# A change to a kernel

A Trainium2 kernel in raw Bass. Each change is traced through the code before it is run; then its result is given, and at the end why.

## The inputs

From the reference program:

~~~python
kernel_name = 'mk_xattn_ffn_d2_seqx_r8_c159d5'
~~~

The reference program's inputs, by name, type and shape:

~~~text
x: float32 [32, 64, 512]
ctx_4096: float32 [32, 64, 512]
mask_BxSxS2_ff1: float32 [32, 64, 64]
mask_1x1xSxS2_ff0: float32 [1, 1, 64, 64]
L0_xattn_wq: float32 [512, 4096]
L0_xattn_wk: float32 [512, 1024]
L0_xattn_wv: float32 [512, 1024]
L0_xattn_wo: float32 [4096, 512]
L0_ffn_qweight_gu: uint32 [64, 2752]
L0_ffn_qzeros_gu: uint32 [4, 344]
L0_ffn_scales_gu: float32 [4, 2752]
L0_ffn_g_idx_gu: int32 [512]
L0_ffn_qweight_down: uint32 [172, 512]
L0_ffn_qzeros_down: uint32 [10, 64]
L0_ffn_scales_down: float32 [10, 512]
L0_ffn_g_idx_down: int32 [1376]
L1_xattn_q_proj_w: float32 [4096, 512]
L1_xattn_k_proj_w: float32 [1024, 512]
L1_xattn_v_proj_w: float32 [1024, 512]
L1_xattn_o_proj_w: float32 [512, 4096]
L1_xattn_q_norm_w: float32 [128]
L1_xattn_k_norm_w: float32 [128]
L1_ffn_Wq: float32 [64, 512]
L1_ffn_Wr: float32 [48, 64]
L1_ffn_aux_keys: float32 [128, 64]
L1_ffn_aux_values: float32 [128, 512]
L1_ffn_Wvd: float32 [32, 512]
L1_ffn_Wvu: float32 [512, 32]
L1_ffn_Wu1: float32 [128, 512]
L1_ffn_bu1: float32 [128]
L1_ffn_Wu2: float32 [1, 128]
L1_ffn_bu2: float32 [1]
L1_ffn_gate_w1: float32 []
L1_ffn_gate_bias: float32 []
L1_ffn_log_rel: float32 [128]
~~~

## The kernel

This version passes the check below. Parts that the changes do not touch are left out, as marked.

~~~python
from contextlib import ExitStack
import numpy as np
import concourse.bass as bass
from concourse import mybir
F32 = mybir.dt.float32
F16 = mybir.dt.float16
BF16 = mybir.dt.bfloat16
U32 = mybir.dt.uint32
I32 = mybir.dt.int32
U8 = mybir.dt.uint8
ALU = mybir.AluOpType
ACTF = mybir.ActivationFunctionType
AX = mybir.AxisListType.X
RMAX = bass.bass_isa.ReduceOp.max
NB, SQ, D = 32, 64, 512
T = NB * SQ
NH, NKV, DH = 32, 8, 128
KT = D // 128
TC = 512
NC = T // TC
# ... lines 21 to 53 left out
def build(nc, din, out):
    ctx = ExitStack()
    with ctx:
# ... lines 57 to 63 left out
        PE, ACT, DVE, POOL, SP = Queue(), Queue(), Queue(), Queue(), Queue()
# ... lines 65 to 71 left out
            ACT.wait(*w)
            return ACT.put(lambda e: e.activation(o, i, f, **kw), sem)
        def tt(o, a, b, op, sem=None, w=(), q=None):
            q = q or DVE
            q.wait(*w)
            return q.put(lambda e: e.tensor_tensor(o, a, b, op), sem)
        def ts(o, a, s1, s2, op0, op1, sem=None, w=(), q=None):
            q = q or DVE
            q.wait(*w)
            if op1 is None:
                return q.put(lambda e: e.tensor_scalar(o, a, s1, None, op0), sem)
            return q.put(lambda e: e.tensor_scalar(o, a, s1, s2, op0, op1), sem)
        def stt(o, a, s, b, op0, op1, sem=None, w=()):
            DVE.wait(*w)
            return DVE.put(lambda e: e.scalar_tensor_tensor(o, a, s, b, op0, op1), sem)
        def red(o, i, op, sem=None, w=(), absv=False):
            DVE.wait(*w)
            if absv:
                return DVE.put(lambda e: e.tensor_reduce(o, i, AX, op, apply_absolute_value=True), sem)
            return DVE.put(lambda e: e.tensor_reduce(o, i, AX, op), sem)
        def recip(o, i, sem=None, w=()):
            DVE.wait(*w)
            return DVE.put(lambda e: e.reciprocal(o, i), sem)
        def fill(o, v, sem=None, w=(), q=None):
            q = q or DVE
            q.wait(*w)
            return q.put(lambda e: e.memset(o, v), sem)
        def dma(o, i, sem, w=(), q=None):
            q = q or SP
            q.wait(*w)
            return q.put(lambda e: e.dma_start(o, i), sem, 16)
        def allmax(o, i, sem, w=()):
            POOL.wait(*w)
            return POOL.put(lambda e: e.partition_all_reduce(o, i, 128, RMAX), sem)
        X = sb("X", [128, T // 128, D], F32)
        CTB = sb("CTB", [128, 4096 * NC], F16)
        XTB = sb("XTB", [128, 4096 * NC], F16)
        WB = [sb(f"WB{i}", [128, 10240], F16) for i in range(2)]
        STG = sb("STG", [128, 4096], F32)
        AR = sb("AR", [128, 11776], F32)
        LNB = sb("LNB", [128, 2, D], F32)
        CST = sb("CST", [128, 516], F32)
        SHC = sb("SHC", [128, 1], U32)
        SML = sb("SML", [128, 256], F32)
        ONEB = sb("ONEB", [128, 2], BF16)
        PB = [ctx.enter_context(nc.psum_tensor(f"PB{i}", [128, 512], F32)) for i in range(8)]
        def parts(buf):
            return [[buf[:, (2 * c + n) * 2048:(2 * c + n + 1) * 2048].rearrange("p (k t) -> p k t", k=KT)
                     for c in range(NC)] for n in range(2)]
        CT, XT = parts(CTB), parts(XTB)
        IDN = CST[:, 0:128]
        COST, SINT = CST[:, 128:192], CST[:, 192:256]
        COSK, SINK = CST[:, 256:384], CST[:, 384:512]
        IDXG, IDXD = CST[:, 512:513], CST[:, 513:514]
        ONEF = CST[:, 514:515]
        small = [0]
        def sm(n):
            a = small[0]
            small[0] += n
            assert small[0] <= 256
            return SML[:, a:a + n]
        arena = [0]
        def view(words, dt, **dims):
            a = arena[0]
            arena[0] += words
            assert arena[0] <= 11776, arena[0]
            v = AR[:, a:a + words]
            return v if dt == F32 else v.bitcast(dt)
        def wset(i):
            w = WB[i]
            q = [w[:, n * 2048:(n + 1) * 2048].rearrange("p (k n) -> p k n", k=4) for n in range(2)]
            kv = [w[:, 4096 + n * 1024:4096 + (n + 1) * 1024].rearrange("p (k n) -> p k n", k=4) for n in range(2)]
            o = [w[:, 6144 + n * 2048:6144 + (n + 1) * 2048].rearrange("p (k n) -> p k n", k=4) for n in range(2)]
            return q, kv, o
        WSET = [wset(0), wset(1)]
        bank_free = [()] * 8
        class Ring:
            def __init__(self, banks):
                self.banks, self.n = banks, 0
            def take(self):
                i = self.banks[self.n % len(self.banks)]
                self.n += 1
                PE.wait(*bank_free[i])
                return i, PB[i]
            def release(self, i, *marks):
                bank_free[i] = marks
        ring = Ring(list(range(8)))
        c_cst = dma(CST[:, :], din["const_f"], S("cst"))
        c_sh = dma(SHC[:, :], din["const_u"], S("cst2"))
        XM = [None] * 16
        xv = din["x"].rearrange("(t p) d -> p t d", p=128)
        def load_x(c):
            m = dma(X[:, 4 * c:4 * c + 4, :], xv[:, 4 * c:4 * c + 4, :], S(f"x{c}"))
            for t in range(4):
                XM[4 * c + t] = m
        c_one = fill(ONEB[:, :], 1.0, S("one"))
        NRM = sm(4)
        def norm_scale(p, r, am, mark, mul=1.0):
            a = allmax(NRM[:, 0:1], am, S("ns_all"), [mark] + norm_scale.last)
            a = ts(NRM[:, 1:2], NRM[:, 0:1], 2.0 ** -100, 2.0 ** 100, ALU.max, ALU.min, S("ns"), [a])
            a = ts(NRM[:, 2:3].bitcast(U32), NRM[:, 1:2].bitcast(U32), 0x7F800000, None, ALU.bitwise_and, None,
                   S("ns"), [a])
            a = ts(p, NRM[:, 2:3], mul, None, ALU.mult, None, S("ns"), [a])
            b = recip(r, p, S("ns"), [a])
            norm_scale.last = [b]
            return b
        norm_scale.last = []
        class Stage:
            free = [()] * 8
            n = 0
            area = [STG[:, 0:2048], STG[:, 2048:4096]] + \
                [b[:, 4096 * c:4096 * c + 4096].bitcast(F32) for c in (2, 3) for b in (XTB, CTB)] + \
                [AR[:, 3072:5120], AR[:, 8704:10752]]
        def stage(i=None):
            if i is None:
                i = Stage.n % 2
                Stage.n += 1
            SP.wait(*Stage.free[i])
            return i, Stage.area[i]
        def finish(steps):
            for _ in steps:
                pass
        def chain(*gens):
            for g in gens:
                yield from g
        CTP, CTR, AMX = sm(4), sm(4), sm(2)
        CT_ready = [None] * NC
        CT_used = [[] for _ in range(NC)]
        CT_scaled = [None] * NC
        am_free = [(), ()]
        def ctx_steps(c, q=None):
            i, st = stage()
            m = dma(st.rearrange("p (k t) -> p k t", k=4),
                    din["ctxT"].rearrange("(k p) t -> p k t", p=128)[:, :, c * TC:(c + 1) * TC], S(f"stg{i}"))
            yield
            a = red(AMX[:, 1:2], st, ALU.max, S("amx"), [m] + list(am_free[1]), absv=True)
            yield
            b = norm_scale(CTP[:, c:c + 1], CTR[:, c:c + 1], AMX[:, 1:2], a)
            am_free[1] = [b]
            CT_scaled[c] = b
            hi, lo = [[CT[n][c][:, k, :] for k in range(KT)] for n in range(2)]
            src = [st[:, k * TC:(k + 1) * TC] for k in range(KT)]
            h = [act(hi[k], src[k], ACTF.Copy, S("ct_hi"), [b] + CT_used[c], scale=CTR[:, c:c + 1]) for k in range(KT)]
            if q is POOL:
                h = [act(src[k], src[k], ACTF.Copy, S("ct_hi"), [h[k]], scale=CTR[:, c:c + 1]) for k in range(KT)]
            for half in range(2):
                yield
                for k in (2 * half, 2 * half + 1):
                    if q is POOL:
                        l = tt(lo[k], src[k], hi[k], ALU.subtract, S("ct_lop"), [h[k]], q=POOL)
                    else:
                        l = stt(lo[k], src[k], CTR[:, c:c + 1], hi[k], ALU.mult, ALU.subtract, S("ct_lo"), [h[k], b])
            Stage.free[i] = CT_ready[c] = [h[-1], l]
        LNS, LNM, LNV, LNR, LNC = sm(24), sm(8), sm(4), sm(4), sm(4)
        ln_free = [[], []]
        XT_ready = [None] * NC
        XT_used = [[] for _ in range(NC)]
        c_half = fill(LNC[:, :], -0.5, S("one"))
        lns_free = [[]]
        def tile_stats(c, t):
            return DVE_bn(LNS[:, 6 * t:6 * t + 6], X[:, 4 * c + t, :], [XM[4 * c + t]] + lns_free[0])
        def ln_stats(c, todo=range(4)):
            for t in todo:
                a = tile_stats(c, t)
            a = (S("ln"), S("ln").count)
            for t in range(4):
# ... lines 238 to 246 left out
        def ln_steps(c):
            r = ln_stats(c)
            yield
            late = []
            for half in range(2):
                tiles, ns = (2 * half, 2 * half + 1), []
                for t in tiles:
                    ns.append(ts(LNB[:, t % 2, :], X[:, 4 * c + t, :], LNM[:, 2 * t:2 * t + 1], LNR[:, t:t + 1],
                                 ALU.subtract, ALU.mult, S("ln_x"), [r] + ln_free[t % 2]))
                lns_free[0] = [ns[-1]]
                for f in late:
                    f()
                late = []
                yield
                for t, n in zip(tiles, ns):
                    i, bank = ring.take()
                    for k in range(KT):
                        m = tp(bank[:, k * 128:(k + 1) * 128], LNB[:, t % 2, k * 128:(k + 1) * 128], IDN, S("ln_t"),
                               [n, c_cst])
                    ln_free[t % 2] = [m]
                    src = bank[:, :].rearrange("p (k t) -> p k t", k=4)
                    hi, lo = [XT[n][c][:, :, t * 128:(t + 1) * 128] for n in range(2)]
                    h = act(hi, src, ACTF.Copy, S("xt_hi"), [m] + XT_used[c])
                    def low(i=i, src=src, hi=hi, lo=lo, h=h):
                        l = tt(lo, src, hi, ALU.subtract, S("xt_lo"), [h])
                        ring.release(i, l)
                        XT_ready[c] = [h, l]
                    late.append(low)
                yield
            for f in late:
                f()
            yield
        QT = [view(1024, F16) for _ in range(2)]
        KTT = [view(256, F16) for _ in range(2)]
        V = [[view(256, F16).rearrange("p (t d) -> p t d", t=4) for _ in range(2)] for _ in range(2)]
        KF = view(512, F32).rearrange("p (t d) -> p t d", t=4)
        KR = view(512, F32).rearrange("p (t d) -> p t d", t=4)
        M1 = [view(512, F32) for _ in range(2)]
# ... lines 285 to 287 left out
        PT = [view(512, F16).rearrange("p (a b n) -> p a b n", a=2, b=4) for _ in range(2)]
        AT = [view(1024, F16).rearrange("p (h t) -> p h t", h=4) for _ in range(2)]
# ... lines 290 to 306 left out
        class G:
            w_used = [[], [], [], [], [], []]
# ... lines 309 to 322 left out
        def prep_steps(L, g, kind, place=None, q_lo=None):
# ... lines 324 to 358 left out
            used = G.w_used[par * 3 + kind]
# ... lines 360 to 382 left out
        G.co_used = [[], []]
        PWN = sm(4)
        def kv_proj(L, g, c, uv, co_ready, between):
# ... lines 386 to 390 left out
            for half in range(2):
                i, bank = ring.take()
                PE.wait(*ready)
                for t2 in range(2):
# ... lines 395 to 397 left out
                    for k in range(KT):
# ... lines 399 to 425 left out
            G.w_used[par * 3 + 1] = CT_used[c] = [m]
# ... lines 427 to 436 left out
        G.kss_used, G.wqk = [], []
# ... lines 438 to 446 left out
        def q_proj(L, g, c, h, marks):
# ... lines 448 to 452 left out
            for k in range(KT):
# ... lines 454 to 457 left out
            if h == 3:
                G.w_used[par * 3] = [m]
# ... lines 460 to 505 left out
        G.rsq_used = []
# ... lines 507 to 600 left out
        def wo_proj(L, g, c, halves, co_ready, between):
# ... lines 602 to 621 left out
            G.w_used[par * 3 + 2] = [m]
            G.co_used[par] = [a]
        def attention(L, units, during, early=lambda u: False, after_last=lambda t: None, in_first=lambda: None):
# ... lines 625 to 640 left out
            front(0, "kv", in_first)
# ... lines 642 to 652 left out
            for u, (g, c) in enumerate(units):
# ... lines 654 to 664 left out
                steps = during(u)
                q_steps = steps if early(u) else iter(())
# ... lines 667 to 673 left out
                else:
                    wo_proj(L, *waiting, lambda t: next(steps, None))
                    waiting = None
                pt = p_turn(ps)
                if not more:
                    next(steps, None)
                def between(t):
# ... lines 681 to 686 left out
                    next(steps, None)
# ... lines 688 to 692 left out
                if more:
                    next(steps, None)
                    front(u + 1, "qn")
                waiting = (g, c, pv(u % 2, pt + d["v"]), d["co"])
                finish(steps)
# ... lines 698 to 722 left out
        class F:
            tabs, gu_ready, d_ready = [], {}, {}
            gu_used, d_used, h_used, sg_free = [[], [], []], [[], [], []], [[], []], [[], []]
            last = []
        def tables_scales(kind):
# ... lines 728 to 732 left out
            f = fill(dst, 0.0, S("tab_z"), tab_used[kind](), q=POOL)
# ... lines 734 to 741 left out
            F.tabs.append(l)
            yield
        def tables_zeros(kind):
# ... lines 745 to 754 left out
            a = ts(dst, uz, 1.0, None, ALU.add, None, S("tab"), [a] + tab_used[kind]())
            Stage.free[0] = Stage.free[1] = [a]
            F.tabs.append(a)
            yield
        def tables_groups(kind):
# ... lines 760 to 768 left out
            a = ts(dst, gf, idx[0:64, :], None, ALU.is_equal, None, S("tab"), [a, c_cst] + tab_used[kind]())
            Stage.free[0] = Stage.free[1] = [a]
            F.tabs.append(a)
            yield
        def tables_factors():
# ... lines 774 to 776 left out
            F.tabs.append(b)
            yield
        tab_used = [lambda: G.w_used[0] + G.w_used[1], lambda: G.w_used[0] + G.w_used[1] + G.w_used[2]]
        def unpack(q, w, n, zp, sc, hi, lo, free, marks):
            a = ts(q.bitcast(U32), q.bitcast(U32), SHC[0:w, :], 15, ALU.logical_shift_right, ALU.bitwise_and, S("uq"), marks)
            iz, bz = ring.take()
            PE.wait(*F.tabs)
# ... lines 784 to 801 left out
        def dequant_load(s):
# ... lines 803 to 805 left out
            for k in range(KT):
# ... lines 807 to 818 left out
        def dequant(s, k):
            n = sum(step_tiles(s))
            i, q, m = Dq.gu
            cols = [slice(j * INTER + 256 * s, j * INTER + 256 * s + n) for j in range(2)]
            oh = OHG[:, k * 128:(k + 1) * 128]
            marks, last = unpack(q[:, k, :], 128, 2 * n,
                                 [(j * n, oh[0:4, :], ZPT[:, cols[j]]) for j in range(2)],
                                 [(j * n, oh, SCT[:, cols[j]]) for j in range(2)],
                                 GUW[place(s)][0][:, k, 0:2 * n], GUW[place(s)][1][:, k, 0:2 * n], F.gu_used[place(s)], [m, c_sh])
            F.gu_ready[s] = F.gu_ready.get(s, []) + marks
            if k == KT - 1:
                Stage.free[i] = marks
        def dequant_d(s, j):
# ... lines 832 to 834 left out
            marks, last = unpack(q[0:w, j, :], w, 512, [(0, OHD[0:10, f0:f0 + w], ZPD)], [(0, OHD[:, f0:f0 + w], SCD)],
                                 DW[place(s)][0][0:w, j, :], DW[place(s)][1][0:w, j, :], F.d_used[place(s)], [m, c_sh])
            F.d_ready[s] = F.d_ready.get(s, []) + marks
            if j == len(step_tiles(s)) - 1:
                Stage.free[i] = marks
            F.tab_used = [last]
        def ffn_up(s, c):
            n, hb = sum(step_tiles(s)), (4 * s + c) % 2
            hm = []
            for j, w in enumerate(step_tiles(s)):
                bk = []
                for half in range(2):
                    i, bank = ring.take()
                    PE.wait(*F.gu_ready[s], *XT_ready[c])
                    cols = slice(half * n + j * 128, half * n + j * 128 + w)
                    e = 0
                    for k in range(KT):
# ... lines 852 to 858 left out
                a = act(sg[0:w, :], bg[0:w, :], ACTF.Silu, S("silu"), [mg] + F.sg_free[j] + F.tabs, scale=PGU[0:w, :])
# ... lines 860 to 862 left out
                h = act(HB[hb][0][0:w, j, :], sg[0:w, :], ACTF.Copy, S("h_hi"), [b] + F.h_used[hb])
                l = tt(HB[hb][1][0:w, j, :], sg[0:w, :], HB[hb][0][0:w, j, :], ALU.subtract, S("h_lo"), [h], q=POOL)
                F.sg_free[j] = [l]
                hm += [h, l]
            F.gu_used[place(s)] = [mu]
            if s == 4:
                F.gu0_used = [mu]
            XT_used[c] = [mu]
            return hm
        def ffn_down(s, c, hm):
            hb = (4 * s + c) % 2
            tiles = step_tiles(s)
            for t in range(4):
                i, bank = ring.take()
                PE.wait(*F.d_ready[s], *hm)
                e, last = 0, 3 * len(tiles) - 1
                for j, w in enumerate(tiles):
                    for x, y in ((0, 0), (0, 1), (1, 0)):
                        m = mm(bank[:, :], HB[hb][x][0:w, j, t * 128:(t + 1) * 128], DW[place(s)][y][0:w, j, :],
                               e == 0, e == last, S("y") if e == last else None)
                        e += 1
                xs = X[:, 4 * c + t, :]
                a = stt(xs, bank[:, :], CY[:, :], xs, ALU.mult, ALU.add, S("x_add"), [m, XM[4 * c + t]] + F.tabs)
                ring.release(i, a)
                XM[4 * c + t] = a
            F.h_used[hb] = F.d_used[place(s)] = [m]
            if s == 4:
                F.gu0_used = F.gu0_used + [m]
            F.last = [m, a]
        def ffn(during):
            prev = None
            for s in range(6):
                for c in range(NC):
                    steps = during(s, c)
                    if s < 5 and c == 0:
                        dequant_load(s + 1)
                        dequant_load_d(s + 1)
                    next(steps, None)
                    hm = ffn_up(s, c)
                    next(steps, None)
                    if (s, c) == (5, 3):
                        yield
                    if prev:
                        ffn_down(*prev)
                    next(steps, None)
                    if s < 5:
                        if c < 2:
                            dequant(s + 1, 2 * c)
                            dequant(s + 1, 2 * c + 1)
                        elif c == 2:
                            for j in range(len(step_tiles(s + 1))):
                                dequant_d(s + 1, j)
                    prev = (s, c, hm)
                    finish(steps)
            ffn_down(*prev)
        def setup_l1():
            i, st = stage()
            m = dma(st[:, 0:128], din["qnw"].to_broadcast([128, 128]), S(f"stg{i}"))
            m = dma(st[:, 128:256], din["knw"].to_broadcast([128, 128]), S(f"stg{i}"))
            for half in range(2):
                mk = dma(MASK1[64 * half:64 * half + 64, :], din["mask1"], S("mask1"), G.kf_free)
            w = st[:, 256:384]
            a = tt(w, st[:, 0:128], st[:, 128:256], ALU.mult, S("l1"), [m])
            a = red(AMX[:, 0:1], w, ALU.max, S("amx"), [a] + list(am_free[0]), absv=True)
            b = norm_scale(PWN[:, 0:1], PWN[:, 1:2], AMX[:, 0:1], a)
            am_free[0] = [b]
            a = ts(WQK, w, PWN[:, 1:2], None, ALU.mult, None, S("l1"), [b] + G.kf_free)
            a = ts(PWN[:, 2:3], PWN[:, 0:1], ISQ, None, ALU.mult, None, S("l1"), [a])
            Stage.free[i] = [a]
            G.wqk = [a, mk]
        def some(steps, n):
            for _ in range(n):
                next(steps, None)
                yield
        def call(f, *a):
            f(*a)
            yield
        def in_turn(*gens):
            gens = list(gens)
            while gens:
                for g in list(gens):
                    try:
                        next(g)
                    except StopIteration:
# ... lines 947 to 956 stand in the diff
        wq2, wkv2, wo2 = [prep_steps(0, 2, k) for k in range(3)]
        def start0():
            ctx0, ln0, mask = ctx_steps(0), ln_steps(0), mask_steps(3)
            next(ctx0)
            next(wkv0)
            load_x(0)
            for steps in (wq0, wkv1, wq1, mask, wo0):
                next(steps, None)
            for c in range(1, NC):
                load_x(c)
            for steps in (ctx0, wkv0, ctx0, wkv0, ctx0):
                next(steps, None)
            finish(ctx0)
            finish(wkv0)
            def in_first():
                for steps in (ln0, wq0, ln0, wq0, ln0, wq0):
# ... lines 973 to 979 stand in the diff
            finish(wkv1)
            finish(mask)
            finish(wq1)
            G.at_used = Stage.free[7]
            finish(first)
        def during0(u):
            g, c = units0[u]
            if u < 8:
                if 1 <= u <= 4:
                    used, i = ((CT_used, 3), (XT_used, 2), (CT_used, 5), (XT_used, 4))[u - 1]
# ... lines 990 to 996 stand in the diff
                if u == 27:
                    return tables_scales(0)
                if u == 28:
                    return chain(tables_zeros(0), tables_groups(0))
                if u == 29:
# ... lines 1002 to 1016 stand in the diff
        wq_b, wkv_b, wo_b = [prep_steps(1, 1, k, None, POOL) for k in range(3)]
# ... lines 1018 to 1035 stand in the diff
                        return some(ln_b[0], 5)
                    return chain(ln_b[0], some(ln_b[1], 2))
            return iter(())
        wpos = [0]
        def tw(rows, words):
            o = wpos[0]
            wpos[0] += words
            assert wpos[0] <= 4096
            return STG[0:rows, o:o + words]
        WQM = tw(128, 256).rearrange("p (k n) -> p k n", k=4)
        WU1 = tw(128, 512).rearrange("p (k n) -> p k n", k=4)
        AVT = tw(128, 512).rearrange("p (k n) -> p k n", k=4)
        WVD = tw(128, 128).rearrange("p (k n) -> p k n", k=4)
        WRT, AKT = tw(64, 48), tw(64, 128)
        WVU, AV3 = tw(32, 512), tw(128, 512)
        T1T, RKT = tw(32, 128), tw(48, 128)
        WU2, BU1, LREL, BU2, GWT, GBT = tw(128, 2), tw(128, 1), tw(128, 128), tw(128, 1), tw(128, 1), tw(128, 1)
        ALL1 = tw(128, 128)
        M8, MX4, SM4, RC4 = tw(128, 32), tw(128, 4), tw(128, 4), tw(128, 4)
        LNS2, LNM2 = tw(128, 24), tw(128, 8)
        VAR, LGT, GATE = sm(16), sm(16), sm(16)
        TOT = sm(4)
        def tail_place(c):
            x, k = [b[:, c * 4096:(c + 1) * 4096].bitcast(F32) for b in (XTB, CTB)]
            return [x] + [k[:, n * 512:(n + 1) * 512] for n in range(4)] + [x[:, n * 512:(n + 1) * 512] for n in range(4)]
        class R4:
            ready = []
            q, u, rq, w = [None] * NC, [None] * NC, [None] * NC, [None] * NC
        def tail_loads():
            SP.wait(*Stage.free[0], *Stage.free[1])
            for dst, src in (
                (WQM, din["wqm"].rearrange("(k p) n -> p k n", p=128)),
                (WU1, din["wu1"].rearrange("(k p) n -> p k n", p=128)),
                (AVT, din["avT"].rearrange("(k p) n -> p k n", p=128)),
                (WVD, din["wvd"].rearrange("(k p) n -> p k n", p=128)),
                (WRT, din["wrT"]), (AKT, din["akT"]), (WVU, din["wvu"]),
                (WU2[:, 0:1], din["wu2"]), (BU1, din["bu1"]),
                (LREL, din["log_rel"].to_broadcast([128, NSLOT])),
                (BU2, din["bu2"].to_broadcast([128, 1])),
                (GWT, din["gate_w1"].to_broadcast([128, 1])),
                (GBT, din["gate_bias"].to_broadcast([128, 1])),
            ):
                R4.ready = [dma(dst, src, S("tail_w"))]
            R4.ones = fill(ALL1, 1.0, S("tail_one"), list(Stage.free[0]) + list(Stage.free[1]))
        def tail_setup():
            i, bank = ring.take()
            PE.wait(*R4.ready)
            m = mm(bank[0:48, 0:128], WRT, AKT, True, True, S("t_pe"))
            a = act(RKT, bank[0:48, 0:128], ACTF.Copy, S("t_act"), [m] + list(Stage.free[0]) + list(Stage.free[1]))
            ring.release(i, a)
            i, bank = ring.take()
            for k in range(KT):
                m = mm(bank[0:32, 0:128], WVD[:, k, :], AVT[:, k, :], k == 0, k == 3, S("t_pe") if k == 3 else None)
            b = act(T1T, bank[0:32, 0:128], ACTF.Copy, S("t_act"), [m])
            ring.release(i, b)
            yield
            i, bank = ring.take()
            m = mm(bank[:, :], T1T, WVU, True, True, S("t_pe"), [b])
            b = act(AV3, bank[:, :], ACTF.Copy, S("t_act"), [m])
            ring.release(i, b)
            R4.setup = [a, b]
        def tail_front(c, todo=range(4)):
            ht, qy, rq, ug = tail_place(c)[0:4]
            ht = ht.rearrange("p (k t) -> p k t", k=4)
            r = ln_stats(c, todo)
            yield
            for half in range(2):
                tiles, ns = (2 * half, 2 * half + 1), []
                for t in tiles:
                    ns.append(ts(LNB[:, t % 2, :], X[:, 4 * c + t, :], LNM[:, 2 * t:2 * t + 1], LNR[:, t:t + 1],
                                 ALU.subtract, ALU.mult, S("ln_x"), [r] + ln_free[t % 2]))
                lns_free[0] = [ns[-1]]
                vs = []
                for t, n in zip(tiles, ns):
                    b = LNB[:, t % 2, :]
                    vs.append(DVE_bn(LNS2[:, 6 * t:6 * t + 6], b, [n, R4.ones]))
                    xs = X[:, 4 * c + t, :]
                    XM[4 * c + t] = tt(xs, xs, b, ALU.add, S("x_add2"), [n], q=POOL)
                yield
                if half == 0:
                    yield
                for t, n, v in zip(tiles, ns, vs):
                    b = LNB[:, t % 2, :]
                    i, bank = ring.take()
                    for k in range(KT):
# ... lines 1121 to 1129 left out
            if c == NC - 1:
# ... lines 1131 to 1133 left out
            for k in range(KT):
# ... lines 1135 to 1139 left out
            for k in range(KT):
# ... lines 1141 to 1149 left out
        def tail_back(c):
            _, qy, rq, ug, a_, r_, s_, r2_, w_ = tail_place(c)
# ... lines 1152 to 1154 left out
            for t in range(4):
                tok = slice(t * 128, (t + 1) * 128)
                m1 = mm(b_r[:, tok], rq[0:48, tok], RKT, True, True, S("t_pe"))
            ia, b_a = ring.take()
            for t in range(4):
                tok = slice(t * 128, (t + 1) * 128)
                m2 = mm(b_a[:, tok], qy[0:64, tok], AKT, True, True, S("t_pe"))
            il, b_l = ring.take()
            PE.wait(R4.u[c])
            for t in range(4):
                m3 = mm(b_l[:, t:t + 1], ug[:, t * 128:(t + 1) * 128], WU2[:, 0:1], True, True, S("t_pe"))
            lrel = LREL.unsqueeze(1).to_broadcast([128, 4, NSLOT])
            a = stt(r_, b_r[:, :].rearrange("p (t n) -> p t n", t=4), float(1.0 / np.sqrt(np.float32(RDIM))), lrel,
                    ALU.mult, ALU.add, S("t_dve"), [m1] + XT_used[c])
            ring.release(ir, a)
            b = stt(a_, b_a[:, :].rearrange("p (t n) -> p t n", t=4), 0.125, lrel, ALU.mult, ALU.add, S("t_dve"), [m2])
            ring.release(ia, b)
            lg = ts(LGT[:, 4 * c:4 * c + 4], b_l[:, 0:4], BU2, None, ALU.add, None, S("t_dve"), [m3] + R4.ready)
            R4.lg = [lg]
            ring.release(il, lg)
            yield
            for t in range(4):
                x = top8(M8[:, 8 * t:8 * t + 8], r_[:, t, :], [a])
            for t in range(4):
                x = strike(r2_[:, t, :], M8[:, 8 * t:8 * t + 8], r_[:, t, :], [x])
            yield
            x = tt(s_, r2_, r_, ALU.not_equal, S("t_dve"), [x])
            y = ts(r2_, s_, 1.0, BIG, ALU.subtract, ALU.mult, S("t_dve"), [x])
            x = tt(a_, a_, s_, ALU.mult, S("t_dve"), [b, x])
            x = tt(a_, a_, r2_, ALU.add, S("t_dve"), [x, y])
            yield
            x = red(MX4, a_, ALU.max, S("t_dve"), [x])
            x = tt(a_, a_, MX4.unsqueeze(2).to_broadcast([128, 4, NSLOT]), ALU.subtract, S("t_dve"), [x])
            x = act(a_, a_, ACTF.Exp, S("t_act"), [x])
            yield
            x = red(SM4, a_, ALU.add, S("t_dve"), [x])
            x = recip(RC4, SM4, S("t_dve"), [x])
            x = tt(a_, a_, RC4.unsqueeze(2).to_broadcast([128, 4, NSLOT]), ALU.mult, S("t_dve"), [x])
            yield
            yield
            i, bank = ring.take()
            for t in range(4):
                m = tp(bank[:, t * 128:(t + 1) * 128], a_[:, t, :], IDN, S("t_pe"), [x])
            R4.w[c] = act(w_, bank[:, :], ACTF.Copy, S("t_act"), [m])
            ring.release(i, R4.w[c])
            yield
        def tail_values(t):
            i, bank = ring.take()
            c = t // 4
            w_ = tail_place(c)[8]
            m = mm(bank[:, :], w_[:, (t % 4) * 128:(t % 4 + 1) * 128], AV3, True, True, S("t_pe"), [R4.w[c]])
            return t, i, bank, m
        def tail_out(gm, t, i, bank, m):
            xs = X[:, t, :]
            XM[t] = stt(xs, bank[:, :], GATE[:, t:t + 1], xs, ALU.mult, ALU.add, S("fin"), [gm, m, XM[t]])
            ring.release(i, XM[t])
        def top8(o, i, w):
            DVE.wait(*w)
            return DVE.put(lambda e: e.max(o, i), S("t_dve"))
        def strike(o, v, i, w):
            DVE.wait(*w)
            return DVE.put(lambda e: e.match_replace(o, v, i, -3e38), S("t_dve"))
        def gates():
            i, bank = ring.take()
            x = R4.log
            m = mm(bank[:, 0:1], ALL1, TOT[:, 0:1], True, True, S("t_pe"), [x, R4.ones])
            y = ts(TOT[:, 1:2], bank[:, 0:1], 1.0 / T, 1e-6, ALU.mult, ALU.add, S("t_dve"), [m])
            ring.release(i, y)
            y = recip(TOT[:, 2:3], TOT[:, 1:2], S("t_dve"), [y])
            y = ts(GATE, GATE, TOT[:, 2:3], 0.5, ALU.mult, ALU.mult, S("t_dve"), [y, x])
            z = act(VAR, LGT, ACTF.Sigmoid, S("t_act"), [x] + R4.lg)
            y = stt(GATE, VAR, 2.5, GATE, ALU.mult, ALU.add, S("t_dve"), [y, z])
            y = ts(GATE, GATE, 0.0, 5.0, ALU.max, ALU.min, S("t_dve"), [y])
            y = ts(GATE, GATE, 0.5, 1.0 / 1.5, ALU.subtract, ALU.mult, S("t_dve"), [y])
            y = ts(GATE, GATE, 0.0, 1.0, ALU.max, ALU.min, S("t_dve"), [y])
            z = act(VAR, GATE, ACTF.Sigmoid, S("t_act"), [y], scale=GWT, bias=GBT)
            return stt(GATE, VAR, 0.05, VAR, ALU.is_ge, ALU.mult, S("t_dve"), [z])
        late_prep = [prep_steps(1, NKV - 1, k) for k in range(3)]
        front2, back2 = tail_front(2), tail_back(2)
        front3, back3 = tail_front(3, ()), tail_back(3)
        def during1(u):
            g, c = units1[u]
# ... lines 1237 to 1250 stand in the diff
                    return tail_front((u - 27) // 2)
# ... lines 1252 to 1260 stand in the diff
                if t > 0:
                    next(front2)
                tile_stats(NC - 1, t)
        if STAGES >= 1:
            start0()
        if STAGES >= 2:
            ends = G.qt_used + G.kt_used + G.v_used[0] + G.v_used[1] + G.pt_used + G.at_used + G.ss_free + \
                G.m1_free[0] + G.m1_free[1] + G.rt_free[0] + G.rt_free[1] + G.kf_free
            Stage.free[6] = ends
            for i in range(2):
                F.gu_used[i] = F.d_used[i] = F.h_used[i] = F.sg_free[i] = ends
            feed = ffn(during_ffn)
# ... lines 1273 to 1279 stand in the diff
                G.rt_free[0] = G.rt_free[1] = G.ss_free = G.sq_used = G.pt_used = G.at_used = F.last
                finish(second)
        ov = out.rearrange("(t p) d -> p t d", p=128)
        if STAGES >= 4:
            for steps in (front2, front3, front2, front3, front3, front3, front3, front3, front2, back2, front3,
                          back2, back2, back2, front3, back2, back2, back3, back2):
                next(steps, None)
            gm = gates()
            ready = [tail_values(t) for t in range(6)]
            finish(back3)
            for t in range(6, 16):
                tail_out(gm, *ready.pop(0))
                ready.append(tail_values(t))
            for r in ready:
                tail_out(gm, *r)
        for t in range(16):
            dma(ov[:, t, :], X[:, t, :], S("out"), [XM[t]])
        SP.wait((S("out"), S("out").count))
        block = ctx.enter_context(nc.Block())
        block.sync(SP.run)
        block.tensor(PE.run)
        block.scalar(ACT.run)
        block.vector(DVE.run)
        block.gpsimd(POOL.run)
def _constants():
    f = np.float32
    inv = f(1.0) / np.power(f(10000.0), np.arange(0, DH, 2, dtype=f) / f(DH)).astype(f)
    ang = np.arange(SQ, dtype=f)[:, None] * inv[None, :]
    cos = np.concatenate([np.cos(ang), np.cos(ang)], axis=-1).astype(f)
    sin = np.concatenate([-np.sin(ang), np.sin(ang)], axis=-1).astype(f)
    c = np.zeros((128, 516), f)
    c[:, 0:128] = np.eye(128)
    c[:, 128:192] = cos.T
    c[:, 192:256] = sin.T
    c[:, 256:384] = np.concatenate([cos, cos], axis=0)
    c[:, 384:512] = np.concatenate([sin, sin], axis=0)
    p = np.arange(128)
    c[:, 512] = np.where((p % 32 < 4) & (p < 64), p % 32, -1)
    c[:, 513] = np.where((p % 32 < 10) & (p < 64), p % 32, -1)
    c[:, 514] = 1.0
    return c, (4 * (p % 8)).astype(np.uint32).reshape(128, 1)
def kernel(**inputs):
    import concourse.bacc as bacc
    from concourse.bass_utils import run_bass_kernel_spmd
    a = {k: np.asarray(v) for k, v in inputs.items()}
    cf, cu = _constants()
    arrays = {
        "const_f": cf,
        "const_u": cu,
        "x": a["x"].reshape(T, D),
        "ctxT": a["ctx_4096"].reshape(T, D).T,
        "mask0": a["mask_BxSxS2_ff1"],
        "mask1": a["mask_1x1xSxS2_ff0"].reshape(SQ, SQ),
        "scales_gu": a["L0_ffn_scales_gu"], "scales_d": a["L0_ffn_scales_down"],
        "qzeros_gu": a["L0_ffn_qzeros_gu"], "qzeros_d": a["L0_ffn_qzeros_down"],
        "qw_gu": a["L0_ffn_qweight_gu"], "qw_d": a["L0_ffn_qweight_down"],
        "gidx_gu": a["L0_ffn_g_idx_gu"], "gidx_d": a["L0_ffn_g_idx_down"],
        "wq0": a["L0_xattn_wq"], "wk0": a["L0_xattn_wk"], "wv0": a["L0_xattn_wv"], "wo0": a["L0_xattn_wo"],
        "wq1": a["L1_xattn_q_proj_w"].T, "wk1": a["L1_xattn_k_proj_w"].T, "wv1": a["L1_xattn_v_proj_w"].T,
        "wo1": a["L1_xattn_o_proj_w"].T, "qnw": a["L1_xattn_q_norm_w"].reshape(1, 128),
        "knw": a["L1_xattn_k_norm_w"].reshape(1, 128),
        "wqm": a["L1_ffn_Wq"].T, "wu1": a["L1_ffn_Wu1"].T, "avT": a["L1_ffn_aux_values"].T,
        "wvd": a["L1_ffn_Wvd"].T, "wrT": a["L1_ffn_Wr"].T, "akT": a["L1_ffn_aux_keys"].T,
        "wvu": a["L1_ffn_Wvu"].T, "wu2": a["L1_ffn_Wu2"].T, "bu1": a["L1_ffn_bu1"].reshape(128, 1),
        "log_rel": a["L1_ffn_log_rel"].reshape(1, NSLOT), "bu2": a["L1_ffn_bu2"].reshape(1, 1),
        "gate_w1": a["L1_ffn_gate_w1"].reshape(1, 1), "gate_bias": a["L1_ffn_gate_bias"].reshape(1, 1),
    }
    arrays = {k: np.ascontiguousarray(v) for k, v in arrays.items()}
    nc = bacc.Bacc("TRN2", target_bir_lowering=False, num_devices=1)
    din = {k: nc.dram_tensor("in_" + k, v.shape, mybir.dt.from_np(v.dtype), kind="ExternalInput").ap()
           for k, v in arrays.items()}
    out = nc.dram_tensor("out_x", (T, D), F32, kind="ExternalOutput").ap()
    build(nc, din, out)
    r = run_bass_kernel_spmd(nc, [{"in_" + k: v for k, v in arrays.items()}], core_ids=[0])
    return r.results[0]["out_x"].reshape(NB, SQ, D)
~~~

## The check

Each version is built for the chip and then run in the instruction-level simulator with its race detector on. The run must end, and the outputs must be finite and agree with the reference within bounds. A version can fail by a data race, a semaphore race, a deadlock, NaN or inf, wrong values, a read of memory that it has not written, or a refusal by the build. The simulator fills memory that was never written with NaN and refuses most reads of bytes that still belong to an earlier tile.

## Change 1, to the kernel above

~~~diff
--- before.py
+++ after.py
@@ -947,10 +947,9 @@
                         gens.remove(g)
                         continue
                     yield
-        def after_output():
-            for _ in range(4):
+        def empty(n=4):
+            for _ in range(n):
                 yield
-        EARLY = (0, 1, 2, 3, 4)
         units0 = [(g, c) for c in range(NC) for g in range(2)] + [(g, c) for g in range(2, NKV) for c in range(NC)]
         wq0, wkv0, wo0 = [prep_steps(0, 0, k, pl) for k, pl in ((0, 2), (1, None), (2, 4))]
         wq1, wkv1, wo1 = [prep_steps(0, 1, k, pl) for k, pl in ((0, 7), (1, 5), (2, None))]
@@ -973,7 +972,7 @@
                     next(steps, None)
                 finish(wq0)
                 finish(ln0)
-            first = attention(0, units0, during0, lambda u: u in EARLY, after_last0, in_first)
+            first = attention(0, units0, during0, lambda u: u < 5 or u >= 28, after_last0, in_first)
             for steps in (ln0, wq0, first, wkv1, first, wkv1, first, wkv1, first, wkv1, first, mask, first, first, first, first,
                           wq1, first, wq1):
                 next(steps, None)
@@ -990,7 +989,7 @@
                     used[2 + (u > 2)] = list(Stage.free[i])
                 return (lambda: chain(ctx_steps(1), ln_steps(1), wo0), lambda: in_turn(wo1, ctx_steps(2)),
                         lambda: ln_steps(2), lambda: ctx_steps(3), lambda: ln_steps(3), lambda: iter(()),
-                        lambda: chain(wq2, wkv2), lambda: chain(after_output(), wo2))[u]()
+                        lambda: chain(wq2, wkv2), lambda: chain(empty(), wo2))[u]()
             if g + 1 < NKV and c < 3:
                 return prep_steps(0, g + 1, c)
             if STAGES >= 2:
@@ -1002,15 +1001,18 @@
                     return chain(tables_scales(1), tables_factors(), tables_groups(1), tables_zeros(1),
                                  call(dequant_load, 0), call(dequant_load_d, 0))
                 if u == 30:
-                    F.gu_used[2], F.d_used[2] = G.w_used[3], G.w_used[4]
-                    return chain(ln_steps(0), *[call(dequant, 0, k) for k in range(KT)])
+                    return chain(some(ln0, 2), empty(2), ln0, *[call(dequant0, k) for k in range(KT)])
                 if u == 31:
-                    return chain(*[call(dequant_d, 0, j) for j in range(2)], some(ln1, 2))
+                    return chain(empty(5), some(ln1, 2))
             return iter(())
-        ln1, ln2, ln3 = [ln_steps(c) for c in range(1, NC)]
+        def dequant0(k):
+            if k == 0:
+                F.gu_used[2], F.d_used[2] = G.w_used[3], G.w_used[4]
+            dequant(0, k)
+        ln0, ln1, ln2, ln3 = [ln_steps(c) for c in range(NC)]
         def after_last0(t):
             if STAGES >= 2:
-                for steps in ((ln1,), (ln1, ln1), (ln1, ln2), (ln2,))[t]:
+                for steps in ((ln1,), (ln1,), (ln1,), (ln1, ln2))[t]:
                     next(steps, None)
         units1 = [(g, c) for c in range(NC) for g in range(2)] + [(g, c) for g in range(2, NKV - 2) for c in range(NC)] + \
             [(g, c) for c in range(NC) for g in (NKV - 2, NKV - 1)]
@@ -1018,18 +1020,21 @@
         wq_c, wkv_c, wo_c = [prep_steps(1, 2, k) for k in range(3)]
         ln_b = [ln_steps(c) for c in range(NC)]
         def during_ffn(s, c):
-            if s == 0 and c < 2:
-                return chain(ln2, some(ln3, 1)) if c == 0 else ln3
+            if s == 0 and c < 3:
+                return (chain(call(dequant_d, 0, 0), some(ln2, 1), call(dequant_d, 0, 1), some(ln2, 2)),
+                        chain(empty(1), ln2, some(ln3, 2)), chain(empty(1), ln3))[c]
             if STAGES >= 3:
                 if s in (1, 2, 3) and c == 0:
                     for k in range(3):
                         G.w_used[3 + k] = F.gu_used[2] + F.d_used[2]
                     return prep_steps(1, 0, s - 1, 6, POOL)
+                if s == 4 and c == 3:
+                    for k in range(3):
+                        G.w_used[k] = F.tab_used
+                    return chain(call(setup_l1), some(wkv_b, 2))
                 if s == 5:
                     if c == 0:
-                        for k in range(3):
-                            G.w_used[k] = F.tab_used
-                        return chain(wkv_b, call(setup_l1))
+                        return chain(wkv_b, some(wq_b, 2))
                     if c == 1:
                         return chain(wq_b, some(ln_b[0], 1))
                     if c == 2:
@@ -1237,14 +1242,14 @@
             if u < 8:
                 return (lambda: chain(ln_b[1], wo_b), lambda: ln_b[2], lambda: iter(()), lambda: ln_b[3],
                         lambda: iter(()), lambda: iter(()), lambda: chain(wkv_c, wq_c),
-                        lambda: chain(after_output(), wo_c))[u]()
+                        lambda: chain(empty(), wo_c))[u]()
             if g + 1 < NKV - 1 and c < 3:
                 return prep_steps(1, g + 1, c)
             if u == 23:
                 return chain(late_prep[0], late_prep[1])
             if STAGES >= 4:
                 if u == 24:
-                    return chain(after_output(), late_prep[2], call(tail_loads))
+                    return chain(empty(), late_prep[2], call(tail_loads))
                 if u == 25:
                     return tail_setup()
                 if u in (27, 29):
@@ -1252,9 +1257,9 @@
                 if u in (28, 30):
                     return tail_back((u - 28) // 2)
                 if u == 31:
-                    return chain(after_output(), some(front2, 2))
+                    return chain(empty(), some(front2, 2))
             elif u == 24:
-                return chain(after_output(), late_prep[2])
+                return chain(empty(), late_prep[2])
             return iter(())
         def after_last1(t):
             if STAGES >= 4:
@@ -1273,7 +1278,7 @@
             next(feed)
             if STAGES >= 3:
                 G.qt_used = G.kt_used = G.v_used[0] = F.gu0_used
-                second = attention(1, units1, during1, lambda u: u in (0, 1, 3, 6, 23) or 27 <= u <= 30, after_last1)
+                second = attention(1, units1, during1, lambda u: u in (0, 6, 23) or 27 <= u <= 30, after_last1)
                 next(second)
             finish(feed)
             if STAGES >= 3:
~~~

### Trace

1. The hunks, in order.
- H1: `after_output` becomes `empty(n=4)`; `EARLY` goes.
- H2: layer-0 `early` gains u = 28 to 31.
- H3: rename.
- H4: u=30 runs `some(ln0, 2), empty(2), ln0`, then `dequant0` (XT[0], LNB, LNS, ring banks, `F.gu_used[2]`, `F.d_used[2]`); u=31 loses `dequant_d(0, j)`; `after_last0` advances fewer steps.
- H5: `during_ffn`: `dequant_d(0, j)`, ln2, ln3 in s=0; at (4,3) `G.w_used[0..2]`, `setup_l1` (staging, `MASK1`, `WQK`, `PWN`) and two steps of `wkv_b`; two steps of `wq_b` at (5,0).
- H6, H7: renames.
- H8: layer-1 `early` loses u = 1, 3.

2. H1, H3, H6, H7. `empty()` yields four times, as `after_output()` did. The lambda `u < 5` covers the five values of `EARLY`. The issue order is unchanged.

3. H4, the name `ln0`. `start0` binds its own local `ln0 = ln_steps(0)`, and `in_first` closes over that one. `during0` sees the new outer `ln0`, a fresh generator bound before `start0()` is called. No generator is shared.

4. Yield map of `ln_steps`: n1 stats; n2 normalise tiles 0, 1; n3 transpose 0, 1 and write hi; n4 normalise 2, 3 and lows 0, 1; n5 transpose 2, 3; n6 lows 2, 3. After n3 and n5 two banks are held, and `ring.release` comes one step later. `take` waits only on `bank_free[i]`, so seven takes between the second transpose's take and the lows would reuse a held bank on stale marks.

5. H5, is `XT_ready[c]` final before `ffn_up(0, c)` reads it in `PE.wait(*F.gu_ready[s], *XT_ready[c])`?
- ln1: two steps at u=31, four in `after_last0` (t = 0 to 3): six, complete before the FFN.
- ln2: n1 at t=3, after ln1 n6. At (0,0): first `next` runs `dequant_d(0,0)`, second n2, third `dequant_d(0,1)`, `finish` n3, n4. At (0,1): empty, n5, n6, `finish` ln3 n1, n2. Complete before (0,2).
- ln3: at (0,2): empty, n3, n4, `finish` n5, n6. Complete before (0,3).
LNS, LNM, LNR and LNB are shared: each generator's n1 follows the previous n6 and waits on `lns_free[0]`; normalisation waits on `ln_free[t % 2]`.

6. Ring count for step 4's question. At (0,0) n3 and n4 are adjacent in `finish`. At (0,1) n5 takes two banks, `ffn_down(0,0)` takes four, n6 releases: six takes of eight. At (0,2) the same with n3, four takes, n4. In `after_last0` each ln1 step is one t apart, with the takes of `wo_proj` in left-out lines; the old code already spanned one t between n3 and n4. No held bank is retaken in the printed loops.

7. Do the statistics see finished X? `tile_stats` waits on `XM[4*c+t]` as captured when issued. `wo_proj` for a unit is deferred through `waiting` into the next unit. Units 28 to 31 are g=7, c = 0 to 3. Chunk 0's last addition is issued in unit 29, so ln0 n1 may start anywhere in unit 30. Chunk 1's last addition is issued in unit 30, chunk 2's in unit 31, chunk 3's in the closing `wo_proj` that calls `after_last0`. ln1 n1 (unit 31), ln2 n1 (t=3) and ln3 n1 (0,1) each follow their chunk. `ffn_down(0,c)` alters X[c] at (0,c+1), after `PE.wait(*hm)`, which descends from XT[c] and so from the normalising reads.

8. H2 and H4, XT[0] overwrite. The hi write waits `[m] + XT_used[c]`. Chunk 0's last `q_proj` (unit 28) is issued long before unit 30. For ln1, n3 comes in `after_last0`, after unit 29's projections. The update of `XT_used` in `q_proj` is left out.

9. H4, `dequant0`. Place 2 of GUW and DW is guarded by `G.w_used[3]`, `G.w_used[4]`, the parity-1 q and kv weights that g=7 uses. Their last readers are unit 31's projections, issued from unit 30 by `front(u + 1, ...)`. Capturing at `during0(30)` could be stale; `dequant0` captures at step 9 of the chain (2 + 2 + 4 steps precede it). `q_proj` sets `G.w_used[par * 3]` at h == 3, within the early steps if those come one per head. The number of `next(q_steps)` calls is in left-out lines; `empty(2)` after two ln0 steps makes four before any bank is held.

10. H2, table steps at u = 28, 29. `tab_used[kind]()` is evaluated inside the generators: kind 1 includes `G.w_used[2]`, the parity-0 output weights, last read by `wo_proj` of unit 27 during unit 28. Kind 1 runs at u=29, after it. Kind 0 needs `w_used[0]`, `w_used[1]`, final once unit 27's projections were issued in unit 26. Running early leaves both final.

11. H5, `dequant_d(0, j)` at (0,0). In `ffn`, `dequant_load_d(s + 1)` for s+1 = 1 is called before the first `next(steps)`. Question: does `dequant_d(0, 0)` then read step 1's staged weights? `dequant` reads a single slot, `i, q, m = Dq.gu`, not indexed by s, and `Dq.gu` is overwritten by `dequant_load(1)`. For gu this is harmless: `dequant0` for k = 0 to 3 finishes in unit 30. `dequant_d` uses the same three names `i`, `q`, `m`, and its fetch is in left-out lines 832 to 834. With a single slot like `Dq.gu`, `dequant_d(0, j)` unpacks step 1's words with step 0's scales.

12. Staging, independent of the name. `stage()` alternates slots 0 and 1. At u=29 `dequant_load(0)` takes slot a and `dequant_load_d(0)` slot b, if each calls `stage()` once, as `Stage.free[i] = marks` in both consumers indicates. At (0,0) the step-1 loads take a and b again. `Stage.free[b]` was formerly set by `dequant_d(0, 1)` at u=31; now that call is issued after the load, so the DMA overwrites step 0's down weights before they are unpacked. Slot b holds step 1's words either way.

13. Following it. `unpack` shifts in place: `ts(q.bitcast(U32), q.bitcast(U32), SHC, 15, shift, and)`, waiting on `[m, c_sh]`, with `m` the step-1 load under a single slot, hence ordered. At (0,2) `dequant_d(1, j)` unpacks the same `q` again. DW for steps 0 and 1 is finite and wrong. The second unpack waits only on `m`, and slot b's new DMA lacks a mark from a reader of the old load. The Trainium skill, "DMA: Bandwidth & Descriptors", says one queue does not order two DMAs, but the old d load completed before? Only transitive order could show it: the load of slot a waits on `dequant(0,3)`, whose `m` concerns slot a, not b. `Stage.free[b]` predates the first d load, so the two writes to b are unordered unless an unseen wait links them. ScalarE reads of `q` from the first unpack and the second in-place shift are linked through `F.d_ready[0]`, `ffn_down(0,0)` and bank marks, plausibly.

14. H5, (4,3). `F.tab_used` comes from `dequant_d(5, ·)` at (4,2), the last table use. `dequant(5, ·)` and `dequant_d(5, ·)` have set `Stage.free`, so `setup_l1` and `wkv_b` stage safely. `am_free[0]` and `norm_scale.last` guard AMX and NRM. H8 only delays steps ln_b[2], ln_b[3] within their units, two units ahead of use.

15. Weighing. The misplaced `dequant_d(0, j)` is the fault. Two DMAs on semaphore `stg{b}` write slot b with no wait between them: no instruction waits on the first d load before the second is issued, since its only consumer moved later. That double write arrives before any wrong value reaches the output, and the later wait is at the total count, so the data race should be reported first; wrong values follow if the detector treats the queue as ordered.

Verdict before the run: it fails with a data race (chance of passing: 22 in 100).

### Result

The version failed with a data race.

~~~text
RaceCondition: Single-core race (core 0)
WRITE(STG) without proper synchronization with prior op WRITE(STG) that updates s_stg1 to 320, but this WRITE only waited on s_stg1 >= 304. Both are SDMA packets (numbered per (queue, engine) ring, over the whole run, in the order their producers registered them): prior is packets on HWDGE queue of SP (qSPDynamicHW) engines 0,1,2,3,4,5,6,7,8,9,10,11,12,13,14,15 (#58 on engine 0); current is packets on HWDGE queue of SP (qSPDynamicHW) engines 0,1,2,3,4,5,6,7,8,9,10,11,12,13,14,15 (#68 on engine 0): same ring (engine 0), but no packet from #58 up to (not including) #68 carries DMB or WB, and a b [cut]
Prior Instruction I-144 :  SP DMACopy out=[dt.uint32@STG_set+2048:[[4096, 128], [1, 1], [1, 512]]] in=[dt.uint32@in_qw_d_set:[[512, 16], [0, 8], [1, 512]]] queue=qSPDynamicHW mode=Copy oob_is_err=True cce_op=AluOpType.bypass single_packet=False ant_dge_precooked=False  update:S[s_stg1]+=16
Current Instruction I-156 :  SP DMACopy out=[dt.uint32@STG_set+2048:[[4096, 128], [1, 1], [1, 512]]] in=[dt.uint32@in_qw_d_set+16384:[[512, 16], [0, 8], [1, 512]]] queue=qSPDynamicHW mode=Copy oob_is_err=True cce_op=AluOpType.bypass single_packet=False ant_dge_precooked=False  update:S[s_stg1]+=16
~~~

## Trying a fix

Step 12 found it. I-144 is step 0's down-weight load and brings s_stg1 to 320; I-156 is step 1's, waiting only for 304. The message is cut at its end. A repair must issue `dequant_load_d(1)` after `dequant_d(0, 1)`, which sets the slot's marks; moving the load keeps the new interleaving.

~~~diff
--- before.py
+++ after.py
@@ -897,5 +897,4 @@
                     if s < 5 and c == 0:
                         dequant_load(s + 1)
-                        dequant_load_d(s + 1)
                     next(steps, None)
                     hm = ffn_up(s, c)
@@ -907,4 +906,6 @@
                     next(steps, None)
                     if s < 5:
+                        if c == 0:
+                            dequant_load_d(s + 1)
                         if c < 2:
                             dequant(s + 1, 2 * c)
~~~

At (0, 0) the third `next(steps, None)` runs `dequant_d(0, 1)`, so the moved load waits on its marks and step 0's words are unpacked first. The two loads keep their staging order, no `stage()` call falls between them in the printed loops, and `dequant_d(s + 1, j)` still comes at c = 2. No buffer is added. What remains is a fault hidden by the first one, in the early table steps, the held banks or the earlier `setup_l1`, each resting partly on left-out lines. Chance of passing: 77 in 100.

The patched version passed the check.

The run confirms the cure: with `dequant_load_d` behind `dequant_d(0, 1)` the check passes, though the patched version was not run on a chip. It does not prove any hunk alone. The try's "must" is too strong: a buffer of its own for step 1's words, with its own record of the load, would also remove the double write. The patch moves the load for all five values of s, while only s = 0 needs it. For the others no consumer of that slot is issued in between in the printed loops, so only the load's place in SP's queue can change. A move for s = 0 alone would be narrower.

## Why change 1 failed

The code rule is that a slot's consumer must be issued before the next load of that slot, because `stage` reads `Stage.free[i]` when the load is issued. Before the change, `dequant_d(0, j)` at u=31 came ahead of the FFN's loads. The Trainium skill, "DMA: Bandwidth & Descriptors", says that one queue does not order two DMAs' writes. A chip would be harmed: nothing holds the reload back until step 0's words are unpacked (not run).

The trace in hindsight. Steps 12 and 13 decided it: the step-1 load reaches slot b before `dequant_d(0, 1)` sets `Stage.free`. The message settles that b is slot 1, that no unseen wait links the two loads, and that the detector does not treat these two writes as ordered by the queue.

Two details are false. In step 13, "waits only on `m`": the first instruction of `unpack` waits on `[m, c_sh]`. In step 12, "Slot b holds step 1's words either way": the two writes are unordered, so step 0's words may land last in parts of the slot.

Steps 6, 8, 9, 11, 12 and 13 rested in part on left-out lines; step 11's single slot for the down load remains a guess. The second fault named, step 1's words unpacked twice, was not run alone. The patched version lacks it, since `dequant_d(0, 1)` is issued before `dequant_load_d(1)`.

To carry over. When a change moves the consumer of a staged load later, check that it is still issued before the next load into that staging slot. The consumer sets the marks on which that load waits.
